# A change to a kernel

A Trainium2 kernel in raw Bass. Each change is traced through the code before it is run; then its result is given, and at the end why.

## The inputs

From the reference program:

~~~python
kernel_name = 'mk_cond_resid_d4_seqx_r2_44e292'
~~~

The reference program's inputs, by name, type and shape:

~~~text
x: float32 [16, 512, 512]
cond_1024: float32 [16, 512]
L0_cond_Wx: float32 [512, 2048]
L0_cond_Wh: float32 [512, 2048]
L0_cond_b: float32 [2048]
L1_cond_conv_b: float32 [512]
L1_cond_Wp: float32 [512, 128]
L1_cond_bp: float32 [128]
L1_cond_Ws: float32 [512, 64]
L1_cond_bs: float32 [64]
L1_cond_A_log: float32 [64]
L1_cond_dt_log: float32 [64]
L1_cond_Wo: float32 [64, 512]
L1_cond_bo: float32 [512]
L2_cond_base_layer: float32 [512, 512]
L2_cond_w1: float32 [512, 512]
L2_cond_b1: float32 [512]
L2_cond_w2: float32 [512, 8192]
L2_cond_b2: float32 [8192]
L2_cond_ln_g: float32 [512]
L2_cond_ln_b: float32 [512]
L3_cond_W: float32 [512, 1024]
L3_cond_b: float32 [512]
L3_cond_alpha: float32 [512]
~~~

## The kernel

This version passes the check below.

~~~python
import concourse.bass as bass
from concourse import mybir
from contextlib import ExitStack
B = 16
T = 512
D = 512
P = 128
KT = D // P
S = 16
C = S * B
NCH = T // S
NG = 4 * D // P
NGIF = 3 * D // P
GIF = NGIF * B
W1 = KT * B
N = 64
TAPS = 16
R = 8
LAG = 4
EPS = 1e-5
PIECE = 4096
HALO = (TAPS - 1) * B
SMALL = {}
_at = 0
for _name, _n in (("cond", W1), ("b0", NG), ("conv_b", KT), ("bo", KT), ("b3", KT), ("b1", KT), ("ln_g", KT),
                  ("ln_b", KT), ("b2", 2 * KT * R), ("alpha", W1), ("bp", 1), ("bs", 1), ("a_dt", 2),
                  ("mask", C), ("ident", P)):
    SMALL[_name] = slice(_at, _at + _n)
    _at += _n
NSMALL = _at
DVE_VAR, DVE_NORM = 3, 5
DVE_AE = DVE_NORM + KT
DVE_LORA = 26
SETUP_DVE = DVE_LORA + 3 * KT + KT + 2
PE_HIDDEN = 2
CONV_OPS = TAPS * KT
CONV_PER = 9
SCAN_OPS = 9
XW_FIRST = 3
XW_COUNT = {3: 2, 4: 1, 5: 2, 6: 2, 7: 2, 8: 2, 9: 1, 10: 2, 11: 1, 12: 1}
XW_AT, _at = [], 0
for _s in range(S):
    XW_AT.append(range(_at, _at + XW_COUNT.get(_s, 0)))
    _at += XW_COUNT.get(_s, 0)
assert _at == NG
def lora_read(t):
    return DVE_LORA + (3 * t if t < KT else 2 * KT + t) + 1
N_PIECES = 7 + 2 * KT
def cond_resid_kernel(nc, xT, cond_row, small, pieces, outT):
    f32 = mybir.dt.float32
    bf16 = mybir.dt.bfloat16
    ALU = mybir.AluOpType
    ACT = mybir.ActivationFunctionType
    ctx = ExitStack()
    with ctx:
        def sb(name, cols, dt=f32, parts=P):
            return ctx.enter_context(nc.sbuf_tensor(name, [parts, cols], dt))
        def sem(name):
            return ctx.enter_context(nc.semaphore(name))
        wh = [sb(f"wh_{p}", KT * 4 * D, bf16) for p in ("hi", "lo")]
        wx = [sb(f"wx_{p}", KT * 4 * D, bf16) for p in ("hi", "lo")]
        m1 = [sb(f"base_wz_{p}", 2 * KT * D, bf16) for p in ("hi", "lo")]
        m2 = [sb(f"wg_wp_ws_wo_{p}", PIECE, bf16) for p in ("hi", "lo")]
        lra = [sb(f"lora_a_{p}", KT * P, bf16) for p in ("hi", "lo")]
        lrb = [sb(f"lora_b_{p}", D, bf16) for p in ("hi", "lo")]
        def whs(p, kt, ft):
            return wh[p][:, (kt * NG + ft) * P:(kt * NG + ft + 1) * P]
        def wxs(p, kt, ft):
            return wx[p][:, (kt * NG + ft) * P:(kt * NG + ft + 1) * P]
        def bases(p, kt, ot):
            return m1[p][:, kt * D + ot * P:kt * D + (ot + 1) * P]
        def wzs(p, kt, ot):
            return m1[p][:, (KT + kt) * D + ot * P:(KT + kt) * D + (ot + 1) * P]
        def wgs(p, kt, ot):
            return m2[p][:, kt * D + ot * P:kt * D + (ot + 1) * P]
        def wps(p, kt):
            return m2[p][:, KT * D + kt * P:KT * D + (kt + 1) * P]
        def wss(p, kt):
            return m2[p][:, KT * D + D + kt * P:KT * D + D + (kt + 1) * P]
        def wos(p, ot):
            return m2[p][0:N, KT * D + 2 * D + ot * P:KT * D + 2 * D + (ot + 1) * P]
        sp = sb("small_params", NSMALL)
        def par(name, k=None):
            a = SMALL[name]
            return sp[:, a] if k is None else sp[:, a.start + k:a.start + k + 1]
        leak = sb("leak", W1)
        ssm = sb("ssm_params", 8, parts=N)
        decay_t = sb("decay_tile", C, parts=N)
        xw = sb("xw", 2 * S * NG * B)
        x_in = sb("x_in", KT * C)
        x_s = [sb(f"x_{p}", KT * C, bf16) for p in ("hi", "lo")]
        x_res = sb("x_res", KT * C)
        x1 = sb("x1", KT * C)
        win = sb("win", KT * (HALO + C))
        conv = sb("conv", KT * C)
        conv_s = [sb(f"conv_{p}", KT * C, bf16) for p in ("hi", "lo")]
        win_s = conv_s
        x2, x2_s = conv, conv_s
        x3 = sb("x3", KT * C)
        x3_s = [sb(f"x3_{p}", KT * C, bf16) for p in ("hi", "lo")]
        zw = sb("zw", KT * C)
        z_c = sb("z_cur", S * W1)
        zw_c = sb("zw_cur", S * W1)
        outb = sb("outb", KT * C)
        gsum = sb("gate_sums", NG * B)
        fi = sb("sig_f_i", 2 * W1)
        cg = sb("c_and_g", 2 * W1)
        fcig = sb("fc_ig", 2 * W1)
        so = sb("sig_o", W1)
        tc = sb("tanh_c", W1)
        h0 = sb("h0", W1)
        h0_s = sb("h0_split", 2 * W1, bf16)
        s3 = sb("l3_sums", W1)
        gate3 = sb("l3_gate", W1)
        gz = sb("l3_gz", W1)
        hl = sb("l3_h_leak", W1)
        pre3 = sb("l3_pre", W1)
        h3 = sb("l3_h", W1)
        h3_s = sb("l3_h_split", 2 * W1, bf16)
        spa = sb("sp_terms", C, parts=N)
        spe = spl = spa
        spr = sb("sp_relu", C, parts=N)
        bt = sb("b_t", C, parts=N)
        ct = sb("c_t", C, parts=N)
        bu = sb("b_u", C, parts=N)
        vbt = sb("v_bt", C, parts=N)
        state = sb("state", C, parts=N)
        y = sb("y", C, parts=N)
        y_s = [sb(f"y_{p}", C, bf16, parts=N) for p in ("hi", "lo")]
        vm = sb("lora_v", C)
        v_s = [sb(f"lora_v_{p}", C, bf16) for p in ("hi", "lo")]
        crow = outb[0:B, 0:D]
        stats = sb("ln_stats", 16, parts=B)
        ae = x1
        hid = x2
        lrt = x3
        def pb(name):
            return ctx.enter_context(nc.psum_tensor(name, [P, 512], f32))
        p_gif, p_o, p_l3, p_x0, p_x1, p_m0, p_m1, p_p = (
            pb(n) for n in ("p_gif", "p_o", "p_l3", "p_x0", "p_x1", "p_m0", "p_m1", "p_proj"))
        p_x = [p_x0, p_x1]
        p_m = [p_m0, p_m1]
        small_in, piece_in = sem("small_in"), [sem("piece_in_even"), sem("piece_in_odd")]
        piece_split = sem("piece_split")
        x_loaded, res_loaded, out_stored = sem("x_loaded"), sem("res_loaded"), sem("out_stored")
        setup_dve, setup_act, setup_pe = sem("setup_dve"), sem("setup_act"), sem("setup_pe")
        x_split_hi, x_split_lo = sem("x_split_hi"), sem("x_split_lo")
        xw_mm, xw_done = sem("xw_mm"), sem("xw_done")
        gif_mm, o_mm = sem("gif_mm"), sem("o_mm")
        gif_part, gif_sum, o_part, o_sum = sem("gif_part"), sem("gif_sum"), sem("o_part"), sem("o_sum")
        g_tanh, fi_sig, o_sig, c_tanh = sem("g_tanh"), sem("fi_sig"), sem("o_sig"), sem("c_tanh")
        fcig_done, c_new, h0_f32, h0_split, x1_done = (sem(n) for n in ("fcig_done", "c_new", "h0_f32", "h0_split", "x1_done"))
        win_moved, win_hi, win_lo, u_mm, conv_op, conv_hi, conv_lo, proj_mm = (
            sem(n) for n in ("win_moved", "win_hi", "win_lo", "u_mm", "conv_op", "conv_hi", "conv_lo", "proj_mm"))
        sp_abs, c_done, sp_exp, sp_log, scan_op, wo_mm, x2_done, x2_hi, x2_lo = (
            sem(n) for n in ("sp_abs_done", "c_done", "sp_exp_done", "sp_log_done", "scan_op", "wo_mm", "x2_done",
                             "x2_hi_done", "x2_lo_done"))
        v_mm, v_op, l2_mm, x3_done, x3_hi, x3_lo, zw_mm, zw_done, z_moved = (
            sem(n) for n in ("v_mm", "v_op", "l2_mm", "x3_done", "x3_hi_done", "x3_lo_done", "zw_mm", "zw_done", "z_moved"))
        l3_mm, s3_part, s3_sum, l3_gate, l3_gz, l3_pre, l3_h, l3_split, l3_leak, l3_out = (
            sem(n) for n in ("l3_mm", "s3_part", "s3_sum", "l3_gate_done", "l3_gz_done", "l3_pre_done", "l3_h_done",
                             "l3_split", "l3_leak_done", "l3_out_done"))
        def kb(t, lo, n=W1):
            return t[:, lo:lo + n].rearrange("p (k b) -> p k b", b=B)
        def step_cols(t, s):
            return t[:, :].rearrange("p (k c) -> p k c", k=KT)[:, :, s * B:(s + 1) * B]
        def tile(t, k):
            return t[:, k * C:(k + 1) * C]
        def xw_slots(p):
            return xw[:, bass.ds(p * (S * NG * B), S * NG * B)].rearrange("p (t g) -> p t g", t=S)
        def xw_step(p, s):
            return xw[:, bass.ds(p * (S * NG * B) + s * NG * B, NG * B)].rearrange("p (g b) -> p g b", b=B)
        win_v = win[:, :].rearrange("p (k c) -> p k c", k=KT)
        x1_v = x1[:, :].rearrange("p (k c) -> p k c", k=KT)
        h0_v = h0_s[:, :].rearrange("p (k q b) -> p k q b", q=2, b=B)
        h3_v = h3_s[:, :].rearrange("p (k q b) -> p k q b", q=2, b=B)
        block = ctx.enter_context(nc.Block())
        def has_l0(c):
            return not isinstance(c, int) or c < NCH
        def has_mid(c):
            return not isinstance(c, int) or 1 <= c <= NCH
        def has_z(c):
            return not isinstance(c, int) or 2 <= c <= NCH + 1
        def has_l3(c, s):
            return not isinstance(c, int) or 0 <= S * (c - 2) + s - LAG < T
        def iterations(engine, body):
            for c in (0, 1, 2):
                body(c)
            with engine.Fori(3, NCH) as c:
                body(c)
            for c in (NCH, NCH + 1, NCH + 2):
                body(c)
        @block.sync
        def _(sync):
            sync.dma_start(sp[:, :], small).then_inc(small_in, 16)
            sync.dma_start(crow, cond_row).then_inc(small_in, 16)
            sync.dma_start(x_in[:, :], xT[0, :, :]).then_inc(x_loaded, 16)
            for n in range(N_PIECES):
                if 2 <= n < 8:
                    sync.wait_ge(piece_split, n - 1)
                elif n >= 8:
                    sync.wait_ge(setup_pe, PE_HIDDEN + n - 8)
                sync.dma_start(xw[:, (n % 2) * PIECE:(n % 2 + 1) * PIECE], pieces[n, :, :]).then_inc(piece_in[n % 2], 16)
            def body(c):
                if has_l0(c):
                    sync.wait_ge(x_split_hi, c + 1)
                    sync.wait_ge(x_split_lo, c + 1)
                    sync.dma_start(x_in[:, :], xT[c + 1, :, :]).then_inc(x_loaded, 16)
                    if not (isinstance(c, int) and c == 0):
                        sync.wait_ge(x1_done, S * c)
                    sync.dma_start(x_res[:, :], xT[c, :, :]).then_inc(res_loaded, 16)
                if not isinstance(c, int) or c >= 3:
                    sync.wait_ge(l3_out, S * (c - 2))
                    sync.dma_start(outT[c - 3, :, :], outb[:, :]).then_inc(out_stored, 16)
            iterations(sync, body)
            sync.wait_ge(out_stored, 16 * NCH)
            sync.wait_ge(x_loaded, 16 * (NCH + 1))
        @block.gpsimd
        def _(pool):
            def low(dst, src, hi, done, ready, n):
                pool.wait_ge(ready, n)
                nc.gpsimd.tensor_tensor(dst, src, hi, ALU.subtract).then_inc(done, 1)
            low(x_s[1][:, :], x_in[:, :], x_s[0][:, :], x_split_lo, x_split_hi, 1)
            def body(c):
                m = c - 1
                for s in range(S):
                    g3 = S * (c - 2) + s - LAG
                    if s == 0 and has_l0(c):
                        low(x_s[1][:, :], x_in[:, :], x_s[0][:, :], x_split_lo, x_split_hi, c + 2)
                    if s == 0 and has_z(c):
                        low(x3_s[1][:, :], x3[:, :], x3_s[0][:, :], x3_lo, x3_hi, c - 1)
                    if s == 1 and has_mid(c):
                        pool.wait_ge(win_hi, c)
                        nc.gpsimd.tensor_tensor(win_s[1][:, :].rearrange("p (k c) -> p k c", k=KT), win_v[:, :, HALO:],
                                                win_s[0][:, :].rearrange("p (k c) -> p k c", k=KT),
                                                ALU.subtract).then_inc(win_lo, 1)
                    if s == 8 and has_mid(c):
                        low(conv_s[1][:, :], conv[:, :], conv_s[0][:, :], conv_lo, conv_hi, c)
                    if s == 12 and has_mid(c):
                        low(x2_s[1][:, :], x2[:, :], x2_s[0][:, :], x2_lo, x2_hi, c)
                    if has_l3(c, s):
                        if not (isinstance(c, int) and c == 2 and s == LAG):
                            pool.wait_ge(l3_h, g3)
                            pool.wait_ge(l3_pre, g3)
                        else:
                            pool.wait_ge(setup_dve, SETUP_DVE)
                        nc.gpsimd.tensor_tensor(hl[:, :], h3[:, :], leak[:, :], ALU.mult).then_inc(l3_leak, 1)
                        if s == LAG and not (isinstance(c, int) and c == 2):
                            pool.wait_ge(out_stored, 16 * (c - 2))
                        pool.wait_ge(l3_h, g3 + 1)
                        t = (s - LAG) % S
                        nc.gpsimd.tensor_tensor(step_cols(outb, t), kb(z_c, t * W1), kb(h3, 0), ALU.add).then_inc(l3_out, 1)
            iterations(pool, body)
        SETUP_ACT = {}
        @block.scalar
        def _(act):
            done = [0]
            def setup(name, ins):
                ins.then_inc(setup_act, 1)
                done[0] += 1
                SETUP_ACT[name] = done[0]
            act.wait_ge(small_in, 32)
            setup("abs", nc.scalar.activation(ssm[:, 3:5], par("a_dt")[0:N, :], ACT.Abs))
            act.wait_ge(setup_act, 1)
            setup("exp", nc.scalar.activation(ssm[:, 5:7], ssm[:, 3:5], ACT.Exp, scale=-1.0))
            act.wait_ge(setup_act, 2)
            setup("log", nc.scalar.activation(ssm[:, 3:5], ssm[:, 5:7], ACT.Ln, bias=1.0))
            act.wait_ge(setup_dve, DVE_VAR)
            setup("std", nc.scalar.activation(stats[:, 9:10], stats[:, 8:9], ACT.Sqrt))
            act.wait_ge(setup_pe, 2)
            for it in range(KT):
                setup("gelu", nc.scalar.activation(hid[:, it * B:(it + 1) * B], p_p[:, 64 + it * B:64 + (it + 1) * B],
                                                   ACT.Gelu, bias=par("b1", it)))
            def high(dst, src, done, ready, n):
                act.wait_ge(ready, n)
                nc.scalar.activation(dst, src, ACT.Copy).then_inc(done, 1)
            def xw_out(q, par_, ft):
                act.wait_ge(xw_mm, NG * q + ft + 1)
                out = xw_slots(par_)[:, :, ft * B:(ft + 1) * B]
                nc.scalar.activation(out, p_x[ft % 2][:, 0:C].rearrange("p (t b) -> p t b", b=B), ACT.Identity,
                                     bias=par("b0", ft)).then_inc(xw_done, 1)
            high(x_s[0][:, :], x_in[:, :], x_split_hi, x_loaded, 16)
            act.wait_ge(setup_pe, PE_HIDDEN + 2 * KT)
            for ft in range(NG):
                xw_out(0, 0, ft)
            def body(c):
                for s in range(S):
                    g = S * c + s
                    g3 = S * (c - 2) + s - LAG
                    if s == 0 and has_l0(c):
                        act.wait_ge(xw_mm, NG * (c + 1))
                        high(x_s[0][:, :], x_in[:, :], x_split_hi, x_loaded, 16 * (c + 2))
                    if s == 0 and has_z(c):
                        high(x3_s[0][:, :], x3[:, :], x3_hi, x3_done, KT * (c - 1))
                    if has_l0(c):
                        act.wait_ge(gif_sum, g + 1)
                        nc.scalar.activation(cg[:, W1:2 * W1], gsum[:, 0:W1], ACT.Tanh).then_inc(g_tanh, 1)
                        nc.scalar.activation(fi[:, :], gsum[:, W1:3 * W1], ACT.Sigmoid).then_inc(fi_sig, 1)
                        act.wait_ge(o_sum, g + 1)
                        nc.scalar.activation(so[:, :], gsum[:, 3 * W1:4 * W1], ACT.Sigmoid).then_inc(o_sig, 1)
                        act.wait_ge(c_new, g + 1)
                        nc.scalar.activation(tc[:, :], cg[:, 0:W1], ACT.Tanh).then_inc(c_tanh, 1)
                    if has_l3(c, s):
                        act.wait_ge(s3_sum, g3 + 1)
                        nc.scalar.activation(gate3[:, :], s3[:, :], ACT.Sigmoid).then_inc(l3_gate, 1)
                        act.wait_ge(l3_pre, g3 + 1)
                        if not (isinstance(c, int) and c == 2 and s == LAG):
                            act.wait_ge(l3_split, 2 * g3 + 2)
                            act.wait_ge(l3_out, g3)
                        act.wait_ge(l3_leak, g3 + 1)
                        nc.scalar.activation(h3[:, :], pre3[:, :], ACT.Tanh).then_inc(l3_h, 1)
                    if s == 0 and has_mid(c):
                        act.wait_ge(win_moved, 2 * c)
                        nc.scalar.activation(win_s[0][:, :].rearrange("p (k c) -> p k c", k=KT), win_v[:, :, HALO:],
                                             ACT.Copy).then_inc(win_hi, 1)
                    if s == 7 and has_mid(c):
                        high(conv_s[0][:, :], conv[:, :], conv_hi, conv_op, CONV_OPS * c)
                    if s == 9 and has_mid(c):
                        act.wait_ge(proj_mm, c)
                        nc.scalar.activation(spa[:, :], p_p[0:N, 0:C], ACT.Abs, bias=par("bp")[0:N, :]).then_inc(sp_abs, 1)
                        nc.scalar.activation(ct[:, :], p_p[N:P, 0:C], ACT.Tanh, bias=par("bp")[N:P, :]).then_inc(c_done, 1)
                        act.wait_ge(sp_abs, c)
                        nc.scalar.activation(spe[:, :], spa[:, :], ACT.Exp, scale=-1.0).then_inc(sp_exp, 1)
                        act.wait_ge(sp_exp, c)
                        nc.scalar.activation(spl[:, :], spe[:, :], ACT.Ln, bias=1.0).then_inc(sp_log, 1)
                    if s == 11 and has_mid(c):
                        high(x2_s[0][:, :], x2[:, :], x2_hi, x2_done, KT * c)
                    if s in (2, 3) and has_z(c):
                        for ot in (2 * (s - 2), 2 * (s - 2) + 1):
                            act.wait_ge(zw_mm, KT * (c - 2) + 2 * (s - 2) + 2)
                            nc.scalar.activation(tile(zw, ot), p_m[ot // 2][:, (ot % 2) * C:(ot % 2 + 1) * C], ACT.Identity,
                                                 bias=par("b3", ot)).then_inc(zw_done, 1)
                    if has_l0(c):
                        for ft in XW_AT[s]:
                            xw_out(c + 1, (c + 1) % 2, ft)
            iterations(act, body)
        @block.tensor
        def _(pe):
            mm = nc.tensor.matmul
            def three(out, ws, xs, kts, first, last):
                todo = [(k, a, b) for k in kts for a, b in ((0, 0), (0, 1), (1, 0))]
                ins = None
                for n, (k, a, b) in enumerate(todo):
                    ins = mm(out, ws(a, k), xs(b, k), start=first and n == 0, stop=last and n == len(todo) - 1)
                return ins
            pe.wait_ge(setup_dve, DVE_NORM)
            for k in range(KT):
                ins = nc.tensor.transpose(p_p[:, k * B:(k + 1) * B], outb[0:B, k * P:(k + 1) * P], par("ident")[0:B, 0:B])
            ins.then_inc(setup_pe, 1)
            pe.wait_ge(piece_in[0], 16 * 4)
            pe.wait_ge(setup_dve, DVE_AE)
            for it in range(KT):
                for k in range(KT):
                    ins = mm(p_p[:, 64 + it * B:64 + (it + 1) * B], xw[:, k * D + it * P:k * D + (it + 1) * P],
                             ae[:, k * B:(k + 1) * B], start=k == 0, stop=k == KT - 1)
            ins.then_inc(setup_pe, 1)
            pe.wait_ge(setup_act, SETUP_ACT["gelu"])
            for t in range(2 * KT):
                n = 7 + t
                pe.wait_ge(piece_in[n % 2], 16 * (n // 2 + 1))
                if t >= 2:
                    pe.wait_ge(setup_dve, lora_read(t - 2))
                for r in range(R):
                    for k in range(KT):
                        ins = mm(p_m[t % 2][:, r * B:(r + 1) * B],
                                 xw[:, (n % 2) * PIECE + (k * R + r) * P:(n % 2) * PIECE + (k * R + r + 1) * P],
                                 hid[:, k * B:(k + 1) * B], start=k == 0, stop=k == KT - 1)
                ins.then_inc(setup_pe, 1)
            pe.wait_ge(setup_dve, lora_read(2 * KT - 1))
            for t in range(KT):
                ins = nc.tensor.transpose(p_p[:, t * P:(t + 1) * P], lrt[:, t * P:(t + 1) * P], par("ident"))
            ins.then_inc(setup_pe, 1)
            def xw_products(q, ft):
                if isinstance(q, int) and q == 0 and ft < 2:
                    pass
                else:
                    pe.wait_ge(xw_done, NG * q + ft - 1)
                three(p_x[ft % 2][:, 0:C], lambda a, k: wxs(a, k, ft), lambda b, k: tile(x_s[b], k), range(KT),
                      True, True).then_inc(xw_mm, 1)
            def lstm_products(c, s):
                pe.wait_ge(h0_split, 2 * (S * c + s) + 2)
                for ft in range(NG):
                    bank, at = (p_gif, ft) if ft < NGIF else (p_o, ft - NGIF)
                    for k in range(KT):
                        mm(bank[:, at * 2 * B:(at + 1) * 2 * B], whs(0, k, ft), h0_s[:, k * 2 * B:(k + 1) * 2 * B],
                           start=k == 0, stop=False)
                    for k in range(KT):
                        ins = mm(bank[:, at * 2 * B:at * 2 * B + B], whs(1, k, ft), h0_s[:, k * 2 * B:k * 2 * B + B],
                                 start=False, stop=k == KT - 1)
                    if ft == NGIF - 1:
                        ins.then_inc(gif_mm, 1)
                ins.then_inc(o_mm, 1)
            def l3_products(g3):
                pe.wait_ge(l3_split, 2 * g3 + 2)
                for ot in range(KT):
                    for k in range(KT):
                        mm(p_l3[:, ot * 2 * B:(ot + 1) * 2 * B], wgs(0, k, ot), h3_s[:, k * 2 * B:(k + 1) * 2 * B],
                           start=k == 0, stop=False)
                    for k in range(KT):
                        ins = mm(p_l3[:, ot * 2 * B:ot * 2 * B + B], wgs(1, k, ot), h3_s[:, k * 2 * B:k * 2 * B + B],
                                 start=False, stop=k == KT - 1)
                ins.then_inc(l3_mm, 1)
            pe.wait_ge(piece_split, 6)
            pe.wait_ge(setup_dve, SETUP_DVE)
            pe.wait_ge(x_split_hi, 1)
            pe.wait_ge(x_split_lo, 1)
            for ft in range(NG):
                xw_products(0, ft)
            def body(c):
                for s in range(S):
                    if has_l0(c):
                        lstm_products(c, s)
                    if s in (1, 2) and has_z(c):
                        if s == 1:
                            pe.wait_ge(x3_hi, c - 1)
                            pe.wait_ge(x3_lo, c - 1)
                        for ot in (2 * (s - 1), 2 * (s - 1) + 1):
                            three(p_m[ot // 2][:, (ot % 2) * C:(ot % 2 + 1) * C], lambda a, k: wzs(a, k, ot),
                                  lambda b, k: tile(x3_s[b], k), range(KT), True, True).then_inc(zw_mm, 1)
                    if s == 4 and has_mid(c):
                        pe.wait_ge(win_hi, c)
                        pe.wait_ge(win_lo, c)
                        three(p_p[:, C:2 * C], lambda a, k: wss(a, k), lambda b, k: tile(win_s[b], k), range(KT),
                              True, True).then_inc(u_mm, 1)
                    if s == 9 and has_mid(c):
                        pe.wait_ge(conv_hi, c)
                        pe.wait_ge(conv_lo, c)
                        three(p_p[:, 0:C], lambda a, k: wps(a, k), lambda b, k: tile(conv_s[b], k), range(KT),
                              True, True).then_inc(proj_mm, 1)
                    if s == 11 and has_mid(c):
                        pe.wait_ge(scan_op, SCAN_OPS * c)
                        for ot in range(KT):
                            three(p_m[ot // 2][:, (ot % 2) * C:(ot % 2 + 1) * C], lambda a, k: wos(a, ot),
                                  lambda b, k: y_s[b][:, :], (0,), True, True).then_inc(wo_mm, 1)
                    if s == 13 and has_mid(c):
                        pe.wait_ge(x2_hi, c)
                        pe.wait_ge(x2_lo, c)
                        three(p_p[:, 0:C], lambda a, k: lra[a][:, k * P:(k + 1) * P], lambda b, k: tile(x2_s[b], k),
                              range(KT), True, True).then_inc(v_mm, 1)
                    if s in (14, 15) and has_mid(c):
                        pe.wait_ge(v_op, 3 * c)
                        for ot in (2 * (s - 14), 2 * (s - 14) + 1):
                            out = p_m[ot // 2][:, (ot % 2) * C:(ot % 2 + 1) * C]
                            three(out, lambda a, k: bases(a, k, ot), lambda b, k: tile(x2_s[b], k), range(KT), True, False)
                            three(out, lambda a, k: lrb[a][:, ot * P:(ot + 1) * P], lambda b, k: v_s[b][:, :], (0,),
                                  False, True).then_inc(l2_mm, 1)
                    if has_l0(c) and XW_AT[s]:
                        if s == XW_FIRST:
                            pe.wait_ge(x_split_hi, c + 2)
                            pe.wait_ge(x_split_lo, c + 2)
                        for ft in XW_AT[s]:
                            xw_products(c + 1, ft)
                    if has_l3(c, s):
                        l3_products(S * (c - 2) + s - LAG)
            iterations(pe, body)
        @block.vector
        def _(dve):
            tt, ts, stt = nc.vector.tensor_tensor, nc.vector.tensor_scalar, nc.vector.scalar_tensor_tensor
            n_setup = [0]
            def setup(ins):
                ins.then_inc(setup_dve, 1)
                n_setup[0] += 1
            def settled():
                dve.wait_ge(setup_dve, n_setup[0])
            dve.wait_ge(small_in, 32)
            setup(nc.vector.bn_stats(stats[:, 0:6], crow))
            settled()
            setup(nc.vector.bn_aggr(stats[:, 6:8], stats[:, 0:6]))
            settled()
            setup(ts(stats[:, 8:9], stats[:, 7:8], EPS, None, ALU.add))
            assert n_setup[0] == DVE_VAR
            dve.wait_ge(setup_act, SETUP_ACT["std"])
            setup(nc.vector.reciprocal(stats[:, 10:11], stats[:, 9:10]))
            settled()
            setup(ts(crow, crow, stats[:, 6:7], stats[:, 10:11], ALU.subtract, ALU.mult))
            assert n_setup[0] == DVE_NORM
            dve.wait_ge(setup_pe, 1)
            for k in range(KT):
                setup(ts(ae[:, k * B:(k + 1) * B], p_p[:, k * B:(k + 1) * B], par("ln_g", k), par("ln_b", k),
                         ALU.mult, ALU.add))
            assert n_setup[0] == DVE_AE
            setup(stt(ssm[:, 0:2], par("a_dt")[0:N, :], 0.0, ssm[:, 3:5], ALU.max, ALU.add))
            settled()
            setup(tt(ssm[:, 2:3], ssm[:, 0:1], ssm[:, 1:2], ALU.mult))
            setup(nc.vector.memset(decay_t[:, :], 1.0))
            settled()
            setup(ts(ssm[:, 2:3], ssm[:, 2:3], -1.0, 1.0, ALU.mult, ALU.add))
            setup(nc.vector.memset(decay_t[:, :].rearrange("p (b t) -> p b t", t=S)[:, :, 0], 0.0))
            settled()
            setup(ts(decay_t[:, :], decay_t[:, :], ssm[:, 2:3], None, ALU.mult))
            setup(nc.vector.memset(cg[:, :], 0.0))
            setup(nc.vector.memset(win[:, :], 0.0))
            setup(nc.vector.memset(state[:, :], 0.0))
            setup(ts(leak[:, :], par("alpha"), -1.0, 1.0, ALU.mult, ALU.add))
            setup(nc.vector.tensor_copy(h3[:, :], par("cond")))
            for v, done in ((h0_v, h0_split), (h3_v, l3_split)):
                nc.vector.tensor_copy(v[:, :, 0, :], kb(par("cond"), 0)).then_inc(done, 1)
                dve.wait_ge(done, 1)
                tt(v[:, :, 1, :], kb(par("cond"), 0), v[:, :, 0, :], ALU.subtract).then_inc(done, 1)
            places = [(wh, 0), (wh, PIECE), (wx, 0), (wx, PIECE), (m1, 0), (m2, 0)]
            for n, (dst, at) in enumerate(places):
                src = xw[:, (n % 2) * PIECE:(n % 2 + 1) * PIECE]
                dve.wait_ge(piece_in[n % 2], 16 * (n // 2 + 1))
                setup(nc.vector.tensor_copy(dst[0][:, at:at + PIECE], src))
                settled()
                tt(dst[1][:, at:at + PIECE], src, dst[0][:, at:at + PIECE], ALU.subtract).then_inc(piece_split, 1)
            assert n_setup[0] == DVE_LORA
            for t in range(2 * KT):
                dve.wait_ge(setup_pe, 3 + t)
                if t == KT:
                    settled()
                b2 = sp[:, SMALL["b2"].start + t * R:SMALL["b2"].start + (t + 1) * R]
                out = lrt[:, (t % KT) * P:(t % KT + 1) * P].rearrange("p (b r) -> p r b", r=R)
                setup(tt(out, p_m[t % 2][:, 0:P].rearrange("p (r b) -> p r b", b=B),
                         b2.unsqueeze(2).to_broadcast([P, R, B]), ALU.add))
                settled()
                if t < KT:
                    a = lra[0][:, t * P:(t + 1) * P]
                    setup(nc.vector.tensor_copy(a, lrt[:, t * P:(t + 1) * P]))
                    settled()
                    setup(tt(lra[1][:, t * P:(t + 1) * P], lrt[:, t * P:(t + 1) * P], a, ALU.subtract))
            dve.wait_ge(setup_pe, 3 + 2 * KT)
            setup(nc.vector.tensor_copy(lrb[0][:, :], p_p[:, :]))
            settled()
            setup(tt(lrb[1][:, :], p_p[:, :], lrb[0][:, :], ALU.subtract))
            assert n_setup[0] == SETUP_DVE, n_setup[0]
            settled()
            def conv_tap(c, n):
                j, k = divmod(n, KT)
                base = CONV_OPS * (c - 1)
                src = win[:, k * (HALO + C) + j * B:k * (HALO + C) + j * B + C]
                w = sp[:, SMALL["cond"].start + k * B + j:SMALL["cond"].start + k * B + j + 1]
                if j == 0:
                    ins = ts(tile(conv, k), src, w, par("conv_b", k), ALU.mult, ALU.add)
                else:
                    dve.wait_ge(conv_op, base + n - KT + 1)
                    ins = stt(tile(conv, k), src, w, tile(conv, k), ALU.mult, ALU.add)
                ins.then_inc(conv_op, 1)
            def lstm_step(c, s):
                g = S * c + s
                p = c % 2
                dve.wait_ge(gif_mm, g + 1)
                if s == 0:
                    dve.wait_ge(xw_done, NG * (c + 1))
                    dve.wait_ge(res_loaded, 16 * (c + 1))
                lo = p_gif[:, 0:2 * GIF].rearrange("p (k q b) -> p k q b", q=2, b=B)
                tt(kb(gsum, 0, GIF), lo[:, :, 1, :], xw_step(p, s)[:, 0:NGIF, :], ALU.add).then_inc(gif_part, 1)
                dve.wait_ge(gif_part, g + 1)
                tt(kb(gsum, 0, GIF), lo[:, :, 0, :], kb(gsum, 0, GIF), ALU.add).then_inc(gif_sum, 1)
                dve.wait_ge(o_mm, g + 1)
                lo = p_o[:, 0:2 * W1].rearrange("p (k q b) -> p k q b", q=2, b=B)
                tt(kb(gsum, GIF), lo[:, :, 1, :], xw_step(p, s)[:, NGIF:NG, :], ALU.add).then_inc(o_part, 1)
                dve.wait_ge(o_part, g + 1)
                tt(kb(gsum, GIF), lo[:, :, 0, :], kb(gsum, GIF), ALU.add).then_inc(o_sum, 1)
                dve.wait_ge(g_tanh, g + 1)
                dve.wait_ge(fi_sig, g + 1)
                tt(fcig[:, :], fi[:, :], cg[:, :], ALU.mult).then_inc(fcig_done, 1)
                dve.wait_ge(fcig_done, g + 1)
                tt(cg[:, 0:W1], fcig[:, 0:W1], fcig[:, W1:2 * W1], ALU.add).then_inc(c_new, 1)
                dve.wait_ge(o_sig, g + 1)
                dve.wait_ge(c_tanh, g + 1)
                tt(h0_v[:, :, 0, :], kb(so, 0), kb(tc, 0), ALU.mult).then_inc(h0_split, 1)
                tt(h0[:, :], so[:, :], tc[:, :], ALU.mult).then_inc(h0_f32, 1)
                dve.wait_ge(h0_f32, g + 1)
                dve.wait_ge(h0_split, 2 * g + 3)
                tt(h0_v[:, :, 1, :], kb(h0, 0), h0_v[:, :, 0, :], ALU.subtract).then_inc(h0_split, 1)
                tt(step_cols(x1, s), step_cols(x_res, s), kb(h0, 0), ALU.add).then_inc(x1_done, 1)
            def body(c):
                m = c - 1
                for s in range(S):
                    g3 = S * (c - 2) + s - LAG
                    if s == 0 and has_mid(c):
                        dve.wait_ge(x1_done, S * c)
                        if not (isinstance(c, int) and c == 1):
                            dve.wait_ge(win_lo, c - 1)
                            dve.wait_ge(conv_op, CONV_OPS * (c - 1))
                        nc.vector.tensor_copy(win_v[:, :, 0:HALO], win_v[:, :, C:C + HALO]).then_inc(win_moved, 1)
                        dve.wait_ge(win_moved, 2 * c - 1)
                        nc.vector.tensor_copy(win_v[:, :, HALO:HALO + C], x1_v).then_inc(win_moved, 1)
                    if has_l0(c):
                        lstm_step(c, s)
                    if s == LAG and has_z(c):
                        if not (isinstance(c, int) and c == 2):
                            dve.wait_ge(l3_out, S * (c - 2))
                        nc.vector.tensor_copy(z_c[:, :].rearrange("p (t k b) -> p k t b", k=KT, b=B),
                                              x3[:, :].rearrange("p (k t b) -> p k t b", k=KT, b=B)).then_inc(z_moved, 1)
                        dve.wait_ge(zw_done, KT * (c - 1))
                        nc.vector.tensor_copy(zw_c[:, :].rearrange("p (t k b) -> p k t b", k=KT, b=B),
                                              zw[:, :].rearrange("p (k t b) -> p k t b", k=KT, b=B)).then_inc(z_moved, 1)
                        dve.wait_ge(z_moved, 2 * (c - 1))
                    if s == 0 and has_mid(c):
                        dve.wait_ge(win_moved, 2 * c)
                    conv_now = list(range(CONV_PER * s, min(CONV_PER * (s + 1), CONV_OPS))) if has_mid(c) else []
                    if has_l3(c, s):
                        t = (s - LAG) % S
                        dve.wait_ge(l3_mm, g3 + 1)
                        v = p_l3[:, 0:2 * W1].rearrange("p (k q b) -> p k q b", q=2, b=B)
                        tt(kb(s3, 0), v[:, :, 1, :], kb(zw_c, t * W1), ALU.add).then_inc(s3_part, 1)
                        dve.wait_ge(s3_part, g3 + 1)
                        tt(kb(s3, 0), v[:, :, 0, :], kb(s3, 0), ALU.add).then_inc(s3_sum, 1)
                        for n in conv_now[:2]:
                            conv_tap(c, n)
                        dve.wait_ge(l3_gate, g3 + 1)
                        tt(gz[:, :], gate3[:, :], z_c[:, t * W1:(t + 1) * W1], ALU.mult).then_inc(l3_gz, 1)
                        dve.wait_ge(l3_gz, g3 + 1)
                        dve.wait_ge(l3_leak, g3 + 1)
                        tt(pre3[:, :], gz[:, :], hl[:, :], ALU.add).then_inc(l3_pre, 1)
                        for n in conv_now[2:4]:
                            conv_tap(c, n)
                        dve.wait_ge(l3_h, g3 + 1)
                        nc.vector.tensor_copy(h3_v[:, :, 0, :], kb(h3, 0)).then_inc(l3_split, 1)
                        dve.wait_ge(l3_split, 2 * g3 + 3)
                        tt(h3_v[:, :, 1, :], kb(h3, 0), h3_v[:, :, 0, :], ALU.subtract).then_inc(l3_split, 1)
                        conv_now = conv_now[4:]
                    for n in conv_now:
                        conv_tap(c, n)
                    if s == 10 and has_mid(c):
                        q = SCAN_OPS * (c - 1)
                        dve.wait_ge(sp_abs, c)
                        dve.wait_ge(c_done, c)
                        dve.wait_ge(u_mm, c)
                        ts(spr[:, :], p_p[0:N, 0:C], par("bp")[0:N, :], 0.0, ALU.add, ALU.max).then_inc(scan_op, 1)
                        dve.wait_ge(scan_op, q + 1)
                        dve.wait_ge(sp_log, c)
                        tt(bt[:, :], spr[:, :], spl[:, :], ALU.add).then_inc(scan_op, 1)
                        dve.wait_ge(scan_op, q + 2)
                        stt(bu[:, :], p_p[0:N, C:2 * C], par("bs")[0:N, :], bt[:, :], ALU.add, ALU.mult).then_inc(scan_op, 1)
                        dve.wait_ge(scan_op, q + 3)
                        ts(vbt[:, :].rearrange("p (b t) -> p t b", t=S), bu[:, :].rearrange("p (t b) -> p t b", b=B),
                           ssm[:, 1:2], None, ALU.mult).then_inc(scan_op, 1)
                        dve.wait_ge(scan_op, q + 4)
                        first = vbt[:, :].rearrange("p (b t) -> p b t", t=S)[:, :, 0]
                        last = state[:, :].rearrange("p (b t) -> p b t", t=S)[:, :, S - 1]
                        stt(first, last, ssm[:, 2:3], first, ALU.mult, ALU.add).then_inc(scan_op, 1)
                        dve.wait_ge(scan_op, q + 5)
                        nc.vector.tensor_tensor_scan(state[:, :], decay_t[:, :], vbt[:, :], 0.0, ALU.mult,
                                                     ALU.add).then_inc(scan_op, 1)
                        dve.wait_ge(scan_op, q + 6)
                        tt(y[:, :].rearrange("p (t b) -> p t b", b=B), state[:, :].rearrange("p (b t) -> p t b", t=S),
                           ct[:, :].rearrange("p (t b) -> p t b", b=B), ALU.mult).then_inc(scan_op, 1)
                        dve.wait_ge(scan_op, q + 7)
                        nc.vector.tensor_copy(y_s[0][:, :], y[:, :]).then_inc(scan_op, 1)
                        dve.wait_ge(scan_op, q + 8)
                        tt(y_s[1][:, :], y[:, :], y_s[0][:, :], ALU.subtract).then_inc(scan_op, 1)
                    if s == 11 and has_mid(c):
                        for ot in range(KT):
                            dve.wait_ge(wo_mm, KT * (c - 1) + KT)
                            win_k = win[:, ot * (HALO + C) + HALO:(ot + 1) * (HALO + C)]
                            stt(tile(x2, ot), p_m[ot // 2][:, (ot % 2) * C:(ot % 2 + 1) * C], par("bo", ot), win_k,
                                ALU.add, ALU.add).then_inc(x2_done, 1)
                    if s == 13 and has_mid(c):
                        dve.wait_ge(v_mm, c)
                        base = 3 * (c - 1)
                        tt(vm[:, :], p_p[:, 0:C], par("mask"), ALU.mult).then_inc(v_op, 1)
                        dve.wait_ge(v_op, base + 1)
                        nc.vector.tensor_copy(v_s[0][:, :], vm[:, :]).then_inc(v_op, 1)
                        dve.wait_ge(v_op, base + 2)
                        tt(v_s[1][:, :], vm[:, :], v_s[0][:, :], ALU.subtract).then_inc(v_op, 1)
                    if s in (14, 15) and has_mid(c):
                        for ot in (2 * (s - 14), 2 * (s - 14) + 1):
                            dve.wait_ge(l2_mm, KT * (c - 1) + 2 * (s - 14) + 2)
                            stt(tile(x3, ot), tile(x2, ot), 2.0, p_m[ot // 2][:, (ot % 2) * C:(ot % 2 + 1) * C],
                                ALU.mult, ALU.add).then_inc(x3_done, 1)
            iterations(dve, body)
_OUT = "out_dram"
def kernel(**inputs):
    import numpy as np
    import concourse.bacc as bacc
    from concourse.bass_utils import run_bass_kernel_spmd
    a = {k: np.asarray(v) for k, v in inputs.items()}
    f32 = np.float32
    def tiles(w):
        return w.reshape(w.shape[0] // P, P, -1).transpose(1, 0, 2).reshape(P, -1)
    def column(v):
        return v.reshape(-1, P).T
    xt = a["x"].reshape(B, NCH, S, KT, P).transpose(1, 4, 3, 2, 0).reshape(NCH, P, KT * C)
    xt = np.concatenate([xt, np.zeros((1, P, KT * C), f32)])
    gates = [3, 1, 0, 2]
    def by_gate(w):
        return np.concatenate([w[..., g * D:(g + 1) * D] for g in gates], axis=-1)
    small = np.zeros((P, NSMALL), f32)
    def put(name, v, rows=slice(0, P)):
        small[rows, SMALL[name]] = v
    cond = a["cond_1024"]
    put("cond", tiles(cond.T))
    put("b0", column(by_gate(a["L0_cond_b"])))
    put("conv_b", column(a["L1_cond_conv_b"]))
    put("bo", column(a["L1_cond_bo"]))
    put("b3", column(a["L3_cond_b"]))
    put("b1", column(a["L2_cond_b1"]))
    put("ln_g", column(a["L2_cond_ln_g"]))
    put("ln_b", column(a["L2_cond_ln_b"]))
    put("b2", a["L2_cond_b2"].reshape(2 * KT, P, R).transpose(1, 0, 2).reshape(P, -1))
    put("alpha", np.repeat(column(a["L3_cond_alpha"]), B, axis=1))
    put("bp", a["L1_cond_bp"].reshape(P, 1))
    put("bs", a["L1_cond_bs"].reshape(N, 1), slice(0, N))
    put("a_dt", np.stack([a["L1_cond_A_log"], a["L1_cond_dt_log"]], axis=1), slice(0, N))
    put("mask", np.tile(np.repeat(np.eye(B, dtype=f32), R, axis=0), (1, S)))
    put("ident", np.eye(P, dtype=f32))
    pieces = np.zeros((N_PIECES, P, PIECE), f32)
    for n, w in ((0, a["L0_cond_Wh"]), (2, a["L0_cond_Wx"])):
        t = tiles(by_gate(w))
        pieces[n], pieces[n + 1] = t[:, :PIECE], t[:, PIECE:]
    w3 = a["L3_cond_W"]
    pieces[4] = np.concatenate([tiles(a["L2_cond_base_layer"]), tiles(w3[:, D:].T)], axis=1)
    ws = a["L1_cond_Ws"]
    pieces[5, :, :KT * D + 2 * D] = np.concatenate(
        [tiles(w3[:, :D].T), tiles(a["L1_cond_Wp"]), tiles(np.concatenate([ws, ws], axis=1))], axis=1)
    pieces[5, :N, KT * D + 2 * D:KT * D + 3 * D] = a["L1_cond_Wo"]
    pieces[6, :, :KT * D] = tiles(a["L2_cond_w1"])
    w2 = a["L2_cond_w2"].reshape(KT, P, 2 * KT, P, R).transpose(2, 1, 0, 4, 3)
    pieces[7:] = w2.reshape(2 * KT, P, PIECE)
    arrays = {"xT_dram": xt, "cond_dram": np.ascontiguousarray(cond), "small_dram": small, "pieces_dram": pieces}
    nc = bacc.Bacc("TRN2", target_bir_lowering=False, num_devices=1)
    f = mybir.dt.float32
    args = [nc.dram_tensor(k, v.shape, f, kind="ExternalInput").ap() for k, v in arrays.items()]
    out = nc.dram_tensor(_OUT, (NCH, P, KT * C), f, kind="ExternalOutput").ap()
    cond_resid_kernel(nc, *args, out)
    r = run_bass_kernel_spmd(nc, [arrays], core_ids=[0])
    got = np.asarray(r.results[0][_OUT]).reshape(NCH, P, KT, S, B)
    return np.ascontiguousarray(got.transpose(4, 0, 3, 2, 1).reshape(B, T, D))
~~~

## The check

Each version is built for the chip and then run in the instruction-level simulator with its race detector on. The run must end, and the outputs must be finite and agree with the reference within bounds. A version can fail by a data race, a semaphore race, a deadlock, NaN or inf, wrong values, a read of memory that it has not written, or a refusal by the build. The simulator fills memory that was never written with NaN and refuses most reads of bytes that still belong to an earlier tile.

## Change 1, to the kernel above

~~~diff
--- before.py
+++ after.py
@@ -292,14 +292,6 @@
                         high(x_s[0][:, :], x_in[:, :], x_split_hi, x_loaded, 16 * (c + 2))
                     if s == 0 and has_z(c):
                         high(x3_s[0][:, :], x3[:, :], x3_hi, x3_done, KT * (c - 1))
-                    if has_l0(c):
-                        act.wait_ge(gif_sum, g + 1)
-                        nc.scalar.activation(cg[:, W1:2 * W1], gsum[:, 0:W1], ACT.Tanh).then_inc(g_tanh, 1)
-                        nc.scalar.activation(fi[:, :], gsum[:, W1:3 * W1], ACT.Sigmoid).then_inc(fi_sig, 1)
-                        act.wait_ge(o_sum, g + 1)
-                        nc.scalar.activation(so[:, :], gsum[:, 3 * W1:4 * W1], ACT.Sigmoid).then_inc(o_sig, 1)
-                        act.wait_ge(c_new, g + 1)
-                        nc.scalar.activation(tc[:, :], cg[:, 0:W1], ACT.Tanh).then_inc(c_tanh, 1)
                     if has_l3(c, s):
                         act.wait_ge(s3_sum, g3 + 1)
                         nc.scalar.activation(gate3[:, :], s3[:, :], ACT.Sigmoid).then_inc(l3_gate, 1)
@@ -309,6 +301,14 @@
                             act.wait_ge(l3_out, g3)
                         act.wait_ge(l3_leak, g3 + 1)
                         nc.scalar.activation(h3[:, :], pre3[:, :], ACT.Tanh).then_inc(l3_h, 1)
+                    if has_l0(c):
+                        act.wait_ge(gif_sum, g + 1)
+                        nc.scalar.activation(fi[:, :], gsum[:, W1:3 * W1], ACT.Sigmoid).then_inc(fi_sig, 1)
+                        nc.scalar.activation(cg[:, W1:2 * W1], gsum[:, 0:W1], ACT.Tanh).then_inc(g_tanh, 1)
+                        act.wait_ge(o_sum, g + 1)
+                        nc.scalar.activation(so[:, :], gsum[:, 3 * W1:4 * W1], ACT.Sigmoid).then_inc(o_sig, 1)
+                        act.wait_ge(c_new, g + 1)
+                        nc.scalar.activation(tc[:, :], cg[:, 0:W1], ACT.Tanh).then_inc(c_tanh, 1)
                     if s == 0 and has_mid(c):
                         act.wait_ge(win_moved, 2 * c)
                         nc.scalar.activation(win_s[0][:, :].rearrange("p (k c) -> p k c", k=KT), win_v[:, :, HALO:],
@@ -377,19 +377,23 @@
                     pe.wait_ge(xw_done, NG * q + ft - 1)
                 three(p_x[ft % 2][:, 0:C], lambda a, k: wxs(a, k, ft), lambda b, k: tile(x_s[b], k), range(KT),
                       True, True).then_inc(xw_mm, 1)
+            def gate_products(bank, fts, wait_low):
+                for n, ft in enumerate(fts):
+                    for k in range(KT):
+                        mm(bank[:, n * 2 * B:n * 2 * B + B], whs(1, k, ft), h0_s[:, k * 2 * B:k * 2 * B + B],
+                           start=n == 0 and k == 0, stop=False, skip_group_check=True)
+                if wait_low is not None:
+                    pe.wait_ge(h0_split, wait_low)
+                for n, ft in enumerate(fts):
+                    for k in range(KT):
+                        ins = mm(bank[:, n * 2 * B:(n + 1) * 2 * B], whs(0, k, ft), h0_s[:, k * 2 * B:(k + 1) * 2 * B],
+                                 start=False, stop=ft == fts[-1] and k == KT - 1, skip_group_check=True)
+                return ins
             def lstm_products(c, s):
-                pe.wait_ge(h0_split, 2 * (S * c + s) + 2)
-                for ft in range(NG):
-                    bank, at = (p_gif, ft) if ft < NGIF else (p_o, ft - NGIF)
-                    for k in range(KT):
-                        mm(bank[:, at * 2 * B:(at + 1) * 2 * B], whs(0, k, ft), h0_s[:, k * 2 * B:(k + 1) * 2 * B],
-                           start=k == 0, stop=False)
-                    for k in range(KT):
-                        ins = mm(bank[:, at * 2 * B:at * 2 * B + B], whs(1, k, ft), h0_s[:, k * 2 * B:k * 2 * B + B],
-                                 start=False, stop=k == KT - 1)
-                    if ft == NGIF - 1:
-                        ins.then_inc(gif_mm, 1)
-                ins.then_inc(o_mm, 1)
+                g = S * c + s
+                pe.wait_ge(h0_split, 2 * g + 1)
+                gate_products(p_gif, range(NGIF), 2 * g + 2).then_inc(gif_mm, 1)
+                gate_products(p_o, range(NGIF, NG), None).then_inc(o_mm, 1)
             def l3_products(g3):
                 pe.wait_ge(l3_split, 2 * g3 + 2)
                 for ot in range(KT):
@@ -408,6 +412,8 @@
                 xw_products(0, ft)
             def body(c):
                 for s in range(S):
+                    if has_l3(c, s):
+                        l3_products(S * (c - 2) + s - LAG)
                     if has_l0(c):
                         lstm_products(c, s)
                     if s in (1, 2) and has_z(c):
@@ -450,8 +456,6 @@
                             pe.wait_ge(x_split_lo, c + 2)
                         for ft in XW_AT[s]:
                             xw_products(c + 1, ft)
-                    if has_l3(c, s):
-                        l3_products(S * (c - 2) + s - LAG)
             iterations(pe, body)
         @block.vector
         def _(dve):
@@ -536,7 +540,7 @@
                     dve.wait_ge(conv_op, base + n - KT + 1)
                     ins = stt(tile(conv, k), src, w, tile(conv, k), ALU.mult, ALU.add)
                 ins.then_inc(conv_op, 1)
-            def lstm_step(c, s):
+            def lstm_step(c, s, taps):
                 g = S * c + s
                 p = c % 2
                 dve.wait_ge(gif_mm, g + 1)
@@ -557,6 +561,8 @@
                 tt(fcig[:, :], fi[:, :], cg[:, :], ALU.mult).then_inc(fcig_done, 1)
                 dve.wait_ge(fcig_done, g + 1)
                 tt(cg[:, 0:W1], fcig[:, 0:W1], fcig[:, W1:2 * W1], ALU.add).then_inc(c_new, 1)
+                for n in taps:
+                    conv_tap(c, n)
                 dve.wait_ge(o_sig, g + 1)
                 dve.wait_ge(c_tanh, g + 1)
                 tt(h0_v[:, :, 0, :], kb(so, 0), kb(tc, 0), ALU.mult).then_inc(h0_split, 1)
@@ -577,8 +583,6 @@
                         nc.vector.tensor_copy(win_v[:, :, 0:HALO], win_v[:, :, C:C + HALO]).then_inc(win_moved, 1)
                         dve.wait_ge(win_moved, 2 * c - 1)
                         nc.vector.tensor_copy(win_v[:, :, HALO:HALO + C], x1_v).then_inc(win_moved, 1)
-                    if has_l0(c):
-                        lstm_step(c, s)
                     if s == LAG and has_z(c):
                         if not (isinstance(c, int) and c == 2):
                             dve.wait_ge(l3_out, S * (c - 2))
@@ -598,22 +602,27 @@
                         tt(kb(s3, 0), v[:, :, 1, :], kb(zw_c, t * W1), ALU.add).then_inc(s3_part, 1)
                         dve.wait_ge(s3_part, g3 + 1)
                         tt(kb(s3, 0), v[:, :, 0, :], kb(s3, 0), ALU.add).then_inc(s3_sum, 1)
-                        for n in conv_now[:2]:
+                        for n in conv_now[:1]:
                             conv_tap(c, n)
                         dve.wait_ge(l3_gate, g3 + 1)
                         tt(gz[:, :], gate3[:, :], z_c[:, t * W1:(t + 1) * W1], ALU.mult).then_inc(l3_gz, 1)
                         dve.wait_ge(l3_gz, g3 + 1)
                         dve.wait_ge(l3_leak, g3 + 1)
                         tt(pre3[:, :], gz[:, :], hl[:, :], ALU.add).then_inc(l3_pre, 1)
-                        for n in conv_now[2:4]:
+                        for n in conv_now[1:2]:
                             conv_tap(c, n)
                         dve.wait_ge(l3_h, g3 + 1)
                         nc.vector.tensor_copy(h3_v[:, :, 0, :], kb(h3, 0)).then_inc(l3_split, 1)
                         dve.wait_ge(l3_split, 2 * g3 + 3)
                         tt(h3_v[:, :, 1, :], kb(h3, 0), h3_v[:, :, 0, :], ALU.subtract).then_inc(l3_split, 1)
-                        conv_now = conv_now[4:]
-                    for n in conv_now:
-                        conv_tap(c, n)
+                        conv_now = conv_now[2:]
+                    if has_l0(c):
+                        for n in conv_now[:-1]:
+                            conv_tap(c, n)
+                        lstm_step(c, s, conv_now[-1:])
+                    else:
+                        for n in conv_now:
+                            conv_tap(c, n)
                     if s == 10 and has_mid(c):
                         q = SCAN_OPS * (c - 1)
                         dve.wait_ge(sp_abs, c)
~~~

### Trace

1. Hunks in order.
- Scalar body: the L0 block (`gsum`, `cg`, `fi`, `so`, `tc`; `g_tanh`, `fi_sig`, `o_sig`, `c_tanh`) goes below the L3 block, and sigmoid of f,i now precedes tanh of g.
- Tensor: `gate_products` replaces the loop body of `lstm_products`. It touches `p_gif` columns 0:384, `p_o` columns 0:128, `h0_s`, `h0_split`, `gif_mm` and `o_mm`. The low-weight pass comes first, and there is one `start` per bank.
- Tensor body: `l3_products` (`p_l3`, `h3_s`, `l3_mm`) moves from the end of a step to its start.
- Vector: `lstm_step` takes `taps`, issued after `c_new`. It is called after the z copy, the L3 part and most taps. The L3 gaps hold 1+1 taps instead of 2+2 (`conv`, `win`, `conv_op`).

2. `gate_products` columns. For `p_gif`, n = ft = 0..11 and the last slice is 352:384. For `p_o`, fts = 12..15, n = 0..3, giving 0:128. The readers `p_gif[:, 0:2 * GIF]` (384) and `p_o[:, 0:2 * W1]` (128) use the same layout, with q=0 at n*32 and q=1 at n*32+16. Pass one puts lo-weight × hi-h in q=0; pass two adds hi-weight × (hi, lo) over 32 columns. The terms match the old version.

3. Do the accumulate bits work with one start? The Trainium skill's PSUM page says a first-matmul flag clears the bits of the whole 2 KiB bank on the quadrants written, and that a later unflagged write overwrites where the bit is clear and adds where it is set. The first matmul has n=0, k=0, M=128, so all four quadrants of the bank are cleared. For n=1, k=0 the bits are clear, so it overwrites; k=1..3 add. In pass two, q=0 has bits set and adds, while q=1 has bits clear at k=0 and overwrites, then adds. No second start falls in the bank before the reads. This is the page's own idiom: disjoint columns, start on the first only. `skip_group_check=True` covers the group check; the builder's handling of that keyword is not printed.

4. `h0_split` counts. Setup leaves 2. At step g vector raises it to 2g+3 (high) and, after `dve.wait_ge(h0_split, 2 * g + 3)`, to 2g+4 (low). Tensor at g waits 2g+1, then 2g+2. For g=0 both are met by setup. For g=1, 3 is the high half of step 0 and 4 the low half. For g=511 the waits are 1023 and 1024. Only one increment can meet each: the low one is issued after the high one is seen, and the next high one follows `gif_mm`, which follows tensor's wait for the low one. Pass one reads `k*2*B:k*2*B+B`, only q=0, while vector may be writing q=1; the bytes are disjoint.

5. Can the earlier start overwrite `p_gif` or `p_o` while step g-1 is still reading them? Vector's high write of g-1 waits `o_sig` and `c_tanh`. `o_sig` follows `o_sum`, the last read of `p_o`; `c_tanh` follows `c_new`, after `fi_sig`, after `gif_sum`, the last read of `p_gif`. The 2g+1 wait therefore covers both banks, and no bank collision remains.

6. Scalar's swapped order. `fcig` waits both `g_tanh` and `fi_sig`, so either order serves. `gsum` is rewritten at g+1 only after vector waited `g_tanh`, `fi_sig` and `o_sig` of g. Tanh into `cg[:, W1:2*W1]` at g+1 waits `gif_sum`, which vector reaches only past its `fcig_done` wait of g.

7. Does the new order form a cycle at c=2, s=4 (g3=0)? Tensor runs l3 first, with `l3_split` >= 2 from setup. Vector's z copy waits `zw_done` 4, supplied by scalar at s=2,3 from tensor at s=1,2, all earlier steps. Then vector waits `l3_mm` 1, `l3_gate` 1 (scalar L3, now first), `l3_leak` 1 (gpsimd) and `l3_h` 1. Then `lstm_step` needs tensor's lstm, issued after l3, and scalar's L0, issued after L3. All four queues use the order L3 then L0.

8. Middle chunk, c=5. Step 0 gpsimd: `x_split_hi` and `x3_hi` come from the top of scalar s=0. Gpsimd at s=1 waits `win_hi`, at the end of scalar s=0, whose L0 needs vector L0 at s=0, whose L3 needs gpsimd's s=0 leak, which is earlier. Tensor at s=9 waits `conv_lo` (gpsimd s=8), which waits `conv_hi` (end of scalar s=7). Scalar s=9 waits `proj_mm` after its L0, while tensor issues it after lstm at 9. Tensor s=11 waits `scan_op` 45, from the end of vector s=10, whose `sp_log` is scalar s=9. Tensor s=13 waits `x2_lo` (gpsimd s=12). Tensor s=14 waits `v_op` 15, from vector s=13. Every edge points to an earlier place.
   The next L3 now sits behind tensor's previous-step tail: `xw_products` waits `xw_done` for slot ft-2, which scalar drains in that same step or an earlier one. At chunk end the l3 of s=0 waits `l3_split` from vector s=15, no tail of its own step.

9. Taps. At s=0 the list is 0..8: with L3, 0, 1, then 2..7, then 8 in `lstm_step`. It ascends, so `conv_op` waits of base+n-3 are met by issued taps. At s=7 the list is [63]. With L3 it goes in the first gap; at c=1 it goes through `conv_now[-1:]`, after `c_new` and before `o_sig`. Scalar's `conv_op` wait at s=7 stands after its L0, and tap 63 waits on nothing from scalar, so this closes. For s>=8 or c=0 the list is empty and both slices are empty. At c=32 `has_l0` is false and the `else` issues the rest.

10. First taps against old data. `dve.wait_ge(win_moved, 2 * c)` still precedes them. `conv` is also `x2`, whose last readers, the x3 ops at s=15, precede the window copies that this wait sees complete. Gpsimd's and scalar's reads of `x2` were ordered through `x2_lo`, `x2_hi` and `l2_mm`.

11. Removed ordering by position: `conv_s` is also `win_s`. Scalar overwrites it at s=7, while tensor read it at s=4 for `u_mm`. At s=7 scalar has passed `gif_sum`, fed by `gif_mm` of step 7. At c=32 there is no L0, but `s3_sum` follows `l3_mm` of step 7, issued after the s=4 products. Both orders hold.
    `x1` columns for step 0 are overwritten after the `win_moved` wait, earlier than before relative to the write. `xw` slots for c+1 are written at s>=3 after vector left chunk c-1.

12. L3 buffers. `p_l3` is rewritten after `l3_split` 2g3+2, which follows vector's reads through `s3_sum`, `l3_gate` and `l3_h`. `h3` is rewritten after `l3_split`, `l3_out` and `l3_leak`. The last trip, c=34, s=0..3 (g3 508..511), runs L3 alone on every queue.

13. Weighing. No step left an unordered access, a circular wait or a changed sum. The riskiest new access is pass one's early read of `h0_s` and write of `p_gif`, closed by `pe.wait_ge(h0_split, 2 * g + 1)` together with vector's `o_sig` and `c_tanh` waits. The second risk is the single start per bank, closed by the whole-bank clear. The forecast is a pass.

Verdict before the run: it passes the check (chance of passing: 90 in 100).

### Result

The version passed the check.

## Why change 1 passed

A near version read memory that it had not written, or went out of bounds:

~~~text
RuntimeError: Attempt to read data for sbuf tensor conv (id: 29) accessed memory that's partially uninitialized
~~~

From that version to this one:

~~~diff
--- before.py
+++ after.py
@@ -618,7 +618,7 @@
                         conv_now = conv_now[2:]
                     if has_l0(c):
-                        for n in conv_now[1:]:
+                        for n in conv_now[:-1]:
                             conv_tap(c, n)
-                        lstm_step(c, s, conv_now[:1])
+                        lstm_step(c, s, conv_now[-1:])
                     else:
                         for n in conv_now:
~~~

The easiest thing to break is the order of the convolution taps. `conv_tap` waits for a count, `dve.wait_ge(conv_op, base + n - KT + 1)`, and a count names tap n-4 only if taps are issued in ascending n. This rule comes from the code.

This version issues `conv_now[:-1]` and then passes `conv_now[-1:]` to `lstm_step`. At c=1, s=0 there is no L3 part, so taps 0..7 come first and tap 8 last. Taps 0..3 have j=0 and write the four tiles of `conv`; tap 4 (j=1, k=0) waits for 1, which tap 0 gives.

The near version issued `conv_now[1:]` first and held back `conv_now[:1]`. At c=1, s=0 that is 1..8, then 0. Tap 4 waits for `conv_op` 1, which tap 1 satisfies, and reads `tile(conv, 0)` before tap 0 has written it. The message names sbuf tensor `conv` as partly uninitialized. That tap 4 is the read is likely, since the message prints no instruction.

In the accumulation banks, one start per bank is sound. By the Trainium skill's PSUM page the start clears the bits of the whole bank on the written quadrants, and the first later write to each column that the start itself did not write overwrites.

The trace in hindsight. The forecast was right. Step 9 decided it: the ascending order 0, 1, then 2..7, then 8 keeps the "`conv_op` waits of base+n-3" meaningful. Step 13 nevertheless ranked the early read of `h0_s` as the riskiest access.

Step 7 is false in "All four queues use the order L3 then L0": gpsimd has no L0 step, so three queues (scalar, tensor, vector) do.

Step 12 is false in "runs L3 alone on every queue": at c=34 the sync queue runs no L3 step and issues the `outT[c - 3, :, :]` store, chunk 31. Neither changes the outcome.

Step 3 left the builder's handling of `skip_group_check=True` open; the pass shows that the build accepts it here. A chip run of either version is not run.

To carry over. When a change splits or moves a list of accumulating operations guarded by a counting semaphore, write out the issue order for the first trip and check that each count is still reached by the operation it stands for, especially the ones that initialise the buffer.
